# A change to a kernel

A Trainium2 kernel in raw Bass. Each change is traced through the code before it is run; then its result is given, and at the end why.

## The inputs

From the reference program:

~~~python
kernel_name = 'mk_gnn_ffn_d2_gnn_r32_c33bc7'
~~~

The reference program's inputs, by name, type and shape:

~~~text
x: float32 [3125, 256]
src: int32 [50000]
dst: int32 [50000]
edge_attr_2: float32 [50000, 2]
edge_type_16: int32 [50000]
edge_weight: float32 [50000]
L0_gnn_W_forward: float32 [64, 256]
L0_gnn_W_reverse: float32 [64, 256]
L0_gnn_attn_forward: float32 [1, 4, 64]
L0_ffn_router_w1: float32 [256, 128]
L0_ffn_router_b1: float32 [128]
L0_ffn_router_w2: float32 [128, 6]
L0_ffn_router_b2: float32 [6]
L0_ffn_expert_w1: float32 [6, 256, 256]
L0_ffn_expert_b1: float32 [6, 256]
L0_ffn_expert_w2: float32 [6, 256, 256]
L0_ffn_expert_b2: float32 [6, 256]
L0_ffn_expert_w3: float32 [6, 256, 256]
L0_ffn_expert_b3: float32 [6, 256]
L1_gnn_basis1: float32 [8, 256, 256]
L1_gnn_att1: float32 [16, 8]
L1_gnn_root1: float32 [256, 256]
L1_gnn_bias1: float32 [256]
L1_gnn_ln1_g: float32 [256]
L1_gnn_ln1_b: float32 [256]
L1_gnn_basis2: float32 [8, 256, 256]
L1_gnn_att2: float32 [16, 8]
L1_gnn_root2: float32 [256, 256]
L1_gnn_bias2: float32 [256]
L1_gnn_ln2_g: float32 [256]
L1_gnn_ln2_b: float32 [256]
L1_ffn_router_w: float32 [32, 256]
L1_ffn_router_b: float32 [32]
L1_ffn_W1: float32 [32, 256, 64]
L1_ffn_b1: float32 [32, 64]
L1_ffn_W2: float32 [32, 64, 256]
L1_ffn_b2: float32 [32, 256]
~~~

## The kernel

This version passes the check below. Parts that the changes do not touch are left out, as marked.

~~~python
from contextlib import ExitStack
import concourse.bass as bass
from concourse import mybir
ALU = mybir.AluOpType
ACT = mybir.ActivationFunctionType
AX = mybir.AxisListType
F32 = mybir.dt.float32
BF16 = mybir.dt.bfloat16
I32 = mybir.dt.int32
U32 = mybir.dt.uint32
I16 = mybir.dt.int16
P = 128
N = 3125
NT = 25
G = 5
NG = NT // G
GN = G * P
HB = GN // 2
D = 256
E = 50000
ET = (E + P - 1) // P
U = 4
GT = (ET + U - 1) // U
ETP = GT * U
NOWHERE = 4096
HEADS = 4
F = 64
C0 = F + HEADS
T0W = 2 * C0
MW = F + 1 + HEADS
S0W = HEADS * (F + 1) + 1
R = 16
B = 8
X0 = 6
# ... lines 35 to 39 left out
class Steps:
    def __init__(self, eng, sem):
        self.eng, self.sem = eng, sem
        self.before, self.n, self.turn, self.per_turn = 0, 0, None, 0
    def enter(self, turn, per_turn):
        self.before += self.n
        self.turn, self.per_turn, self.n = turn, per_turn, 0
    def leave(self, turns):
        assert self.n == self.per_turn, f"steps a turn: {self.n}"
        self.before += turns * self.per_turn
        self.turn, self.n = None, 0
    def step(self, ins):
        ins.then_inc(self.sem, 1)
        self.n += 1
        if self.turn is None:
            self.eng.wait_ge(self.sem, self.before + self.n)
        else:
            self.eng.wait_ge(self.sem, self.turn * self.per_turn + (self.before + self.n))
            self.eng.nop(nofuse=True)
def hold(eng, sem, value):
    eng.wait_ge(sem, value)
    eng.nop(nofuse=True)
def build(nc, a, out, STOP=99):
    ctx = ExitStack()
    with ctx:
        def sb(name, shape, dt=F32):
            return ctx.enter_context(nc.sbuf_tensor(name, shape, dt))
        def sem(name):
            return ctx.enter_context(nc.semaphore(name))
# ... lines 69 to 71 left out
        x_res = sb("x_res", [P, NT, D])
        region_a = sb("region_a", [P, 9216])
        region_b = sb("region_b", [P, 4096])
        region_m = sb("region_m", [P, GT * U * MW])
# ... lines 76 to 82 left out
        onehot = sb("onehot", [P, U, P])
# ... lines 84 to 104 left out
        att_cur = sb("att_cur", [P, B])
# ... lines 106 to 117 left out
        h_res = region_a[:, 0:NT * D].rearrange("p (t d) -> p t d", d=D)
        rows_bc = region_a[:, 6656:6656 + 6 * D].rearrange("p (l c d) -> p l c d", l=2, c=3)
        root = region_a[:, 8192:8192 + 4 * D].rearrange("p (l k d) -> p l k d", l=2, k=2)
        negmask = region_a[0:X1, 0:1024].bitcast(BF16)
        ohT = region_a[0:X1, 1024:1024 + GN]
        ohTb = region_a[0:X1, 1664:1664 + GN // 2].bitcast(BF16)
        xb2 = region_a[0:X1, 2048:2048 + D]
        rwT = region_a[:, 2304:2304 + 2 * X1].rearrange("p (k n) -> p k n", k=2)
        rb = region_a[:, 2368:2368 + X1]
        xb1 = region_a[:, 2400:2400 + M1]
        outs = region_a[:, 2432:2432 + G * D].rearrange("p (t d) -> p t d", d=D)
        dir_e = region_b[:, 0:2 * ETP].rearrange("p (t c) -> p t c", c=2)
        rev = region_b[:, 800:800 + U * C0].rearrange("p (j c) -> p j c", c=C0)
        rhs0 = region_b[:, 1072:1072 + U * (S0W + 1)].rearrange("p (j c) -> p j c", c=S0W + 1)
        t0s = region_b[:, 1072:1072 + G * T0W].rearrange("p (j c) -> p j c", c=T0W)
        dstT = region_b[:, 2120:2120 + 512].bitcast(I32).rearrange("p (j c) -> p j c", c=P)
# ... lines 134 to 140 stand in the diff
        at = 16384
# ... lines 142 to 148 stand in the diff
        at += 2 * GN
        xn5 = region_m[:, at:at + G * D].rearrange("p (t d) -> p t d", d=D)
        at += G * D
        xT5 = region_m[:, at:at + 2 * GN].rearrange("p (k n) -> p k n", k=2)
        at += 2 * GN
        rw1 = region_m[:, at:at + 2 * P].rearrange("p (k n) -> p k n", k=2)
        assert at + 2 * P <= GT * U * MW
        xw1 = region_m[:, 0:4096].rearrange("p (k n) -> p k n", k=2)
        xw2 = region_m[:, 4096:8192].rearrange("p (m n) -> p m n", m=M1)
        hmT = region_m[:, 8192:8192 + M1 * GN].rearrange("p (m n) -> p m n", m=M1)
        bank = [ctx.enter_context(nc.psum_tensor(f"bank{i}", [P, 512], F32)) for i in range(8)]
        meta_loaded, x_loaded, gatw_loaded, ident_loaded = map(sem, (
            "meta_loaded", "x_loaded", "gatw_loaded", "ident_loaded"))
        ffn0_loaded, small0_loaded, basis_loaded, rows_loaded, ffn1_loaded = map(sem, (
            "ffn0_loaded", "small0_loaded", "basis_loaded", "rows_loaded", "ffn1_loaded"))
        consts_done, bounds_ready, bounds_max, ranges_done, relidx_done = map(sem, (
            "consts_done", "bounds_ready", "bounds_max", "ranges_done", "relidx_done"))
        attw_done, wcat_done = map(sem, ("attw_done", "wcat_done"))
        var_ready, std_ready, xn_ready, turned, xT_ready = map(sem, (
            "var_ready", "std_ready", "xn_ready", "turned", "xT_ready"))
        t_product, t_staged, t_stored = map(sem, ("t_product", "t_staged", "t_stored"))
# ... lines 170 to 176 stand in the diff
        wrel_done = sem("wrel_done")
        rw1_loaded = sem("rw1_loaded")
        r_rootx, r_based, r_even, r_odd, r_evenout, r_oddout = [
            [sem(f"{n}{l}") for l in range(2)] for n in (
                "r_rootx", "r_based", "r_even", "r_odd", "r_evenout", "r_oddout")]
        r_stored = [[sem(f"r_stored{l}_{c}") for c in range(4)] for l in range(2)]
        e_ready, e_summed, e_read, e_var, e_std, e_posted = [
            [sem(f"{n}{l}") for l in range(2)] for n in (
                "e_ready", "e_summed", "e_read", "e_var", "e_std", "e_posted")]
        got = [[sem(f"got{l}_{j}") for j in range(U)] for l in range(3)]
        used = [[sem(f"used{l}_{j}") for j in range(U)] for l in range(3)]
        x_logits, x_oh, x_ohturned, x_ohT, x_h, x_hT, x_o, x_oread, x_stored = map(sem, (
            "x_logits", "x_oh", "x_ohturned", "x_ohT", "x_h", "x_hT", "x_o", "x_oread", "x_stored"))
        dve_step, pool_step = map(sem, ("dve_step", "pool_step"))
        x_d = a["x"].rearrange("(t p) d -> p t d", p=P)
        gat_rows = gat_table.rearrange("(t p) c -> p t c", p=P)
        rel_rows = [rel_table[l].rearrange("(t p r) d -> p t (r d)", p=P, r=R) for l in range(2)]
        out_rows = out.rearrange("(t p) d -> p t d", p=P)
        small_loads = 6 + 2 * X0
        def walk(eng, t):
            return (eng.value_load(ranges[0:1, 0, bass.ds(t, 1)], min_val=0, max_val=ET),
                    eng.value_load(ranges[0:1, 1, bass.ds(t, 1)], min_val=U, max_val=GT * U),
                    eng.value_load(ranges[0:1, 2, bass.ds(t, 1)], min_val=0, max_val=NT * GT * U))
# ... lines 200 to 203 left out
        def _(sp):
            def load(dst, src, done):
                sp.dma_start(dst, src).then_inc(done, 16)
            sp.nop().then_inc(t_stored, 16)
            for l in range(2):
# ... lines 209 to 221 stand in the diff
            load(onehot[0:F, 2:4, :], a["wr"].rearrange("f (k n) -> f k n", k=2), gatw_loaded)
            load(ring[0:F, 0, 0:HEADS], a["attn_T"], gatw_loaded)
            load(ident[:, :], a["ident"], ident_loaded)
            for e in range(X0):
                for w, name in enumerate(("ew1", "ew2", "ew3")):
                    load(ew[e][w], a[name][e].rearrange("(k p) n -> p k n", p=P), ffn0_loaded)
            load(rb1[:, :], a["rb1"].rearrange("(p o) -> p o", o=1), small0_loaded)
            load(rw2[:, :], a["rw2"], small0_loaded)
            load(rb2[:, :], a["rb2"].partition_broadcast(P), small0_loaded)
            for e in range(X0):
                load(eb1[:, e, :], a["eb1T"][:, e, :], small0_loaded)
                load(eb2[:, e, :], a["eb2T"][:, e, :], small0_loaded)
            load(eb3[:, :], a["eb3"], small0_loaded)
# ... lines 235 to 249 stand in the diff
                    load(root[:, l, :, :], a[f"root{l}"].rearrange("(k p) n -> p k n", p=P), rows_loaded)
            def store_rel(l):
                with sp.Fori(0, NT) as t:
                    for c in range(4):
                        sp.wait_ge(r_evenout[l], t * 4 + (c + 3))
                        sp.wait_ge(r_oddout[l], t * 4 + (c + 3))
                        sp.dma_start(rel_rows[l][:, bass.ds(t, 1), c * 1024:(c + 1) * 1024],
                                     stage[:, c * 1024:(c + 1) * 1024].unsqueeze(1)).then_inc(r_stored[l][c], 16)
# ... lines 258 to 261 left out
            if STOP >= 8:
                sp.wait_ge(r_based[1], NT + 1)
                load(xw1, a["xw1"].rearrange("(k p) n -> p k n", p=P), ffn1_loaded)
                load(xw2, a["xw2"].rearrange("(m p) n -> p m n", p=P), ffn1_loaded)
# ... lines 266 to 270 left out
                with sp.Fori(0, NG) as g:
                    sp.wait_ge(x_oread, g * 3 + 4)
                    sp.dma_start(out_rows[:, bass.ds(g * G, G), :], outs).then_inc(x_stored, 16)
                sp.wait_ge(x_stored, 16 * (NG + 1))
            else:
                last = {1: (s0_read, NT + 1), 3: (f_oread, NG * 21 + 1), 4: (r_based[0], NT + 1),
                        5: (e_posted[0], NT), 6: (r_based[1], NT + 1), 7: (e_posted[1], NT)}[STOP]
                sp.wait_ge(last[0], last[1])
                sp.wait_ge(small0_loaded, small_loads * 16)
                sp.wait_ge(ffn0_loaded, X0 * 3 * 16)
                srct = {4: base, 5: h_res, 6: base}
                sp.dma_start(out_rows, srct[STOP] if STOP in srct else x_res[:, :, :]).then_inc(x_stored, 16)
                sp.wait_ge(x_stored, 32)
        @block.gpsimd
        def _(pool):
# ... lines 286 to 293 left out
            pool.partition_all_reduce(xT5[:, 0, 0:2 * NT], xT5[:, 1, 0:2 * NT], P,
                                      bass.bass_isa.ReduceOp.max).then_inc(bounds_max, 1)
            def gather(l, j, table, width):
                pool.indirect_dma_start(
                    out=ring[:, j, 0:width], out_offset=None, in_=table,
                    in_offset=bass.IndirectOffsetOnAxis(ap=idx4[:, j:j + 1], axis=0)).then_inc(got[l][j], 16)
            pool.wait_ge(meta_loaded, 6 * 16)
            pool.wait_ge(t_stored, 16 * (NG + 1))
            with pool.Fori(0, GT) as i:
# ... lines 303 to 306 left out
            pool.partition_all_reduce(gmx[:, :], mx[:, :], P, bass.bass_isa.ReduceOp.max).then_inc(gmax_ready, 1)
            if STOP >= 3:
                pool.wait_ge(small0_loaded, small_loads * 16)
                steps = Steps(pool, pool_step)
                for l in range(2):
                    pool.wait_ge(basis_loaded, 16 * (l + 1))
# ... lines 313 to 326 stand in the diff
            for l in range(2):
                if STOP >= 5 + 2 * l:
# ... lines 329 to 331 left out
                    with pool.Fori(0, NT) as t:
                        lo, cnt, q0 = walk(pool, t)
                        with pool.Fori(0, cnt, U) as r:
                            for j in range(U):
                                hold(pool, e_ready[l], q0 + r + (j + 1))
                                gather(l, j, rel_table[l], D)
        @block.scalar
        def _(act):
# ... lines 340 to 347 stand in the diff
                hold(act, var_ready, k + 1)
                act.activation(std[:, :], veps[:, :], ACT.Sqrt).then_inc(std_ready, 1)
            def copy_turned(k):
                hold(act, turned, k + 2)
                act.activation(xT5[:, 0, 0:512], bank[0][:, :], ACT.Copy)
                act.activation(xT5[:, 1, 0:512], bank[2][:, :], ACT.Copy)
                act.activation(xT5[:, :, 512:GN], bank[1][:, 0:256].rearrange("p (k n) -> p k n", k=2),
                               ACT.Copy).then_inc(xT_ready, 1)
            with act.Fori(0, NG) as g:
                std_group(g)
                copy_turned(g)
            act.wait_ge(meta_loaded, 6 * 16)
            with act.Fori(0, GT) as i:
                d4 = dir_e[:, bass.ds(i * U, U), :]
                for j in range(U):
                    hold(act, got[2][j], (i + 1) * 16)
                    act.activation(rev[:, j, :], ring[:, j, C0:T0W], ACT.Copy,
                                   scale=d4[:, j, 1:2]).then_inc(g0_rev, 1)
            act.wait_ge(exp_in, 1)
# ... lines 367 to 372 stand in the diff
                            for nb in range(2):
                                hold(act, f_h1, g * (X0 * 4) + (e * 4 + m * 2 + nb + 1))
                                act.activation(h1T[:, e % 2, m, nb * HB:(nb + 1) * HB], bank[nb][:, 0:HB],
                                               ACT.Relu, bias=eb1[:, e, m:m + 1]).then_inc(f_h1T, 1)
                    def h2_out(e):
                        for m in range(2):
                            for nb in range(2):
# ... lines 380 to 387 stand in the diff
                                       bias=rb1[:, 0:1]).then_inc(f_rhT, 1)
                    h1_out(0)
# ... lines 390 to 396 left out
                    act.activation(wT[:, 0:512], bank[6][0:X0, :], ACT.Copy)
                    act.activation(wT[:, 512:GN], bank[7][0:X0, 0:P], ACT.Copy).then_inc(f_wT, 1)
# ... lines 399 to 416 stand in the diff
                    act.activation(std[:, 0:1], veps[:, 0:1], ACT.Sqrt).then_inc(e_std[l], 1)
            for l in range(2):
                if STOP >= 4 + 2 * l:
                    rel_groups(l)
                if STOP >= 5 + 2 * l:
                    seg_std(l)
# ... lines 423 to 430 stand in the diff
                    act.activation(ohT[:, 0:512], bank[3][0:X1, :], ACT.Copy)
                    act.activation(ohT[:, 512:GN], bank[1][0:X1, 256:384], ACT.Copy).then_inc(x_ohT, 1)
                    for m in range(M1):
                        for nb in range(2):
                            u = m * 2 + nb
                            hold(act, x_h, g * (2 * M1) + (u + 1))
                            act.activation(hmT[:, m, nb * HB:(nb + 1) * HB], bank[4 + u % 3][:, 0:HB], ACT.Relu,
# ... lines 438 to 451 stand in the diff
            pe.wait_ge(gatw_loaded, 5 * 16)
            for d in range(2):
                for k in range(2):
                    last = pe.matmul(bank[5][:, (d * 2 + k) * HEADS:(d * 2 + k + 1) * HEADS],
                                     onehot[0:F, 2 * d + k, :], ring[0:F, 0, 0:HEADS], start=True, stop=True)
            last.then_inc(attw_done, 1)
            pe.wait_ge(ident_loaded, 16)
# ... lines 459 to 464 stand in the diff
                            last = pe.matmul(bank[3 + half][:, i * T0W:(i + 1) * T0W],
# ... lines 466 to 470 left out
            with pe.Fori(0, NT) as t:
                lo, cnt, q0 = walk(pe, t)
# ... lines 473 to 487 stand in the diff
                            for nb in range(2):
# ... lines 489 to 495 left out
                    def h2_product(e):
                        hold(pe, f_h1T, g * (X0 * 4) + (e * 4 + 4))
                        for m in range(2):
                            for nb in range(2):
                                u = e * 4 + m * 2 + nb
                                if u >= 2:
                                    hold(pe, f_h2T, g * (X0 * 4) + (u - 1))
# ... lines 503 to 507 left out
                    def o_unit(e, pair, product):
                        u = (e + 1) * 3 + pair
                        hold(pe, f_oread, g * 21 + (max(u - 1, 0) + 1))
                        for i, j in enumerate(range(2 * pair, min(2 * pair + 2, G))):
                            last = product(bank[4 + u % 2][:, i * D:(i + 1) * D], j)
                        last.then_inc(f_o, 1)
                    def o_product(e):
                        hold(pe, f_h2T, g * (X0 * 4) + (e * 4 + 4))
                        def product(o, j):
                            for k in range(2):
                                last = pe.matmul(o, h2T[:, e % 2, k, j * P:(j + 1) * P], ew[e][2][:, k, :],
                                                 start=(k == 0), stop=(k == 1))
# ... lines 520 to 526 stand in the diff
                                             start=(k == 0), stop=(k == 1))
                        last.then_inc(f_rh, 1)
# ... lines 529 to 546 left out
                    for e in range(2, X0):
                        h1_product(e)
# ... lines 549 to 559 stand in the diff
                        for k in range(2):
                            last = pe.matmul(bank[3][:, 0:D], xT5[:, k, j * P:(j + 1) * P], root[:, l, k, :],
                                             start=(k == 0), stop=(k == 1))
                        last.then_inc(r_rootx[l], 1)
                        for c in range(4):
                            for half, (out_of, done) in enumerate(((r_evenout[l], r_even[l]),
                                                                   (r_oddout[l], r_odd[l]))):
                                hold(pe, out_of, g * (4 * G) + (j * 4 + c + 1))
                                for k in range(2):
                                    col = c * 1024 + half * 512
                                    last = pe.matmul(bank[4 + 2 * (c % 2) + half][:, :],
# ... lines 571 to 576 stand in the diff
                    hold(pe, e_read[l], t + 1)
                    zero_product(bank[0], D, True)
                    with pe.Fori(0, cnt, U) as r:
                        for j in range(U):
                            hold(pe, e_ready[l], q0 + r + (j + 1))
                            hold(pe, got[l][j], ((q0 + r) // U) * 16 + 16)
                            pe.matmul(bank[0][:, 0:D], onehot[:, j, :], ring[:, j, :], start=False, stop=False,
                                      skip_group_check=True).then_inc(used[l][j], 1)
# ... lines 585 to 592 stand in the diff
                    edge_sums(l)
# ... lines 594 to 600 stand in the diff
                            last = pe.matmul(bank[7][:, j * X1:(j + 1) * X1], xT5[:, k, j * P:(j + 1) * P],
                                             rwT[:, k, :], start=(k == 0), stop=(k == 1))
# ... lines 603 to 622 left out
                    for pair in range(3):
                        if pair == 2:
                            hold(pe, x_oread, g * 3 + 2)
                        for i, j in enumerate(range(2 * pair, min(2 * pair + 2, G))):
                            o = bank[3 + 4 * (pair % 2)][:, i * D:(i + 1) * D]
# ... lines 628 to 631 left out
                        last.then_inc(x_o, 1)
        @block.vector
# ... lines 634 to 644 stand in the diff
                steps.step(last)
                for j in range(G):
                    last = v.bn_aggr(mv[:, j, :], stats[:, j, :])
                steps.step(last)
# ... lines 649 to 654 stand in the diff
                last.then_inc(xn_ready, 1)
            v.wait_ge(meta_loaded, 6 * 16)
# ... lines 657 to 664 left out
            first = iota_n[:, :].rearrange("p (n q) -> p n q", q=P)[:, :, 0:1].broadcast_to([P, NT, 4])
            def row(x):
                return x.unsqueeze(1).broadcast_to([P, NT, 4])
# ... lines 668 to 693 left out
            while d < NT:
                steps.step(v.tensor_copy(sums[1 - cur][:, 0:d], sums[cur][:, 0:d]))
                steps.step(v.tensor_tensor(sums[1 - cur][:, d:NT], sums[cur][:, d:NT], sums[cur][:, 0:NT - d],
                                           ALU.add))
# ... lines 698 to 701 left out
            v.scalar_tensor_tensor(rel_idx[:, :], src_idx[:, 0:ETP], float(R), et_i, ALU.mult, ALU.add)
# ... lines 703 to 705 left out
            for d in range(2):
                for k in range(2):
                    last = v.tensor_copy(wcat[:, k, d * C0 + F:(d + 1) * C0],
# ... lines 709 to 717 stand in the diff
                    .then_inc(t_staged, 1)
# ... lines 719 to 725 stand in the diff
            v.wait_ge(wcat_done, 1)
            for j in range(U):
                v.tensor_copy(idx4[:, j:j + 1], src_idx[:, j:j + 1]).then_inc(used[2][j], 1)
            with v.Fori(0, GT) as i:
                next4 = src_idx[:, bass.ds(i * U + U, U)]
                m4 = msg[:, bass.ds(i * U, U), :]
                d4 = dir_e[:, bass.ds(i * U, U), :]
                for j in range(U):
                    hold(v, g0_rev, i * U + (j + 1))
                    v.scalar_tensor_tensor(m4[:, j, 0:F], ring[:, j, 0:F], d4[:, j, 0:1], rev[:, j, 0:F],
                                           ALU.mult, ALU.add)
                    v.scalar_tensor_tensor(m4[:, j, F + 1:MW], ring[:, j, F:C0], d4[:, j, 0:1], rev[:, j, F:C0],
                                           ALU.mult, ALU.add)
# ... lines 739 to 741 left out
            scores = msg[:, :, F + 1:MW]
            v.tensor_reduce(mx[:, :], scores.rearrange("p t h -> p h t"), AX.X, ALU.max).then_inc(lmax_ready, 1)
            v.wait_ge(lmax_ready, 1)
            steps.step(v.scalar_tensor_tensor(scores, scores, 0.2, scores, ALU.mult, ALU.max))
            v.wait_ge(gmax_ready, 1)
            steps.step(v.scalar_tensor_tensor(glr[:, :], gmx[:, :], 0.2, gmx[:, :], ALU.mult, ALU.max))
            v.tensor_tensor(scores, scores, glr[:, :].unsqueeze(1).broadcast_to([P, GT * U, HEADS]),
                            ALU.subtract).then_inc(exp_in, 1)
            v.wait_ge(exp_out, 1)
            heads = bank[5][:, 0:S0W - 1].rearrange("p (h c) -> p h c", h=HEADS)
            with v.Fori(0, NT) as t:
                steps.enter(t, 2)
                lo, cnt, q0 = walk(v, t)
                nodes = iota_n[:, bass.ds(t * P, P)]
# ... lines 756 to 768 stand in the diff
                steps.step(v.reciprocal(rden[:, :], den[:, :]))
                v.tensor_copy(rcnt[:, bass.ds(t, 1)], rden[:, HEADS:HEADS + 1])
                xt = x_res[:, bass.ds(t, 1), :].rearrange("p o d -> p (o d)")
                for h in range(HEADS):
                    last = v.scalar_tensor_tensor(xt[:, h * F:(h + 1) * F], heads[:, h, 0:F], rden[:, h:h + 1],
                                                  xt[:, h * F:(h + 1) * F], ALU.mult, ALU.add)
                last.then_inc(s0_read, 1)
            steps.leave(NT)
# ... lines 777 to 782 stand in the diff
                        for pair in range(3):
                            u = (e + 1) * 3 + pair
                            hold(v, f_o, g * 21 + (u + 1))
                            if e >= 0:
                                hold(v, f_oread, g * 21 + (u - 1))
                            js = range(2 * pair, min(2 * pair + 2, G))
                            if e < 0:
                                xs = x_res[:, bass.ds(g * G + js[0], len(js)), :].rearrange("p t d -> p (t d)")
                                last = v.tensor_tensor(xs, bank[4 + u % 2][:, 0:len(js) * D], xs, ALU.add)
                            else:
                                xs = x_res[:, bass.ds(g * G + js[0], len(js)), :]
                                for i, j in enumerate(js):
                                    last = v.scalar_tensor_tensor(
                                        xs[:, i, :], bank[4 + u % 2][:, i * D:(i + 1) * D],
                                        wsel[:, 0, j, e:e + 1], xs[:, i, :], ALU.mult, ALU.add)
# ... lines 798 to 804 stand in the diff
                        rb2[:, :].unsqueeze(1).broadcast_to([P, G, X0]), ALU.add))
                    steps.step(v.tensor_reduce(gate[:, :, 2:3].rearrange("p t o -> p (t o)"), lg[:, :, 0:X0],
# ... lines 807 to 810 left out
                    steps.step(v.tensor_reduce(gate[:, :, 3:4].rearrange("p t o -> p (t o)"), lg[:, :, 0:X0],
                                               AX.X, ALU.add))
                    steps.step(v.reciprocal(gate[:, :, 2:3], gate[:, :, 3:4]))
                    steps.step(v.tensor_tensor(pr[:, :, 0:X0], lg[:, :, 0:X0], each(gate[:, :, 2:3], X0), ALU.mult))
# ... lines 815 to 823 left out
                    steps.step(v.tensor_scalar(gate[:, :, 2:3], gate[:, :, 1:2], 1.0, None, ALU.add))
                    steps.step(v.reciprocal(gate[:, :, 2:3], gate[:, :, 2:3]))
                    steps.step(v.tensor_tensor(gate[:, :, 3:4], gate[:, :, 1:2], gate[:, :, 2:3], ALU.mult))
                    for c in range(2):
                        steps.step(v.tensor_tensor(
                            wsel[:, c], iota_x[:, 0:X0].unsqueeze(1).broadcast_to([P, G, X0]),
                            each(idxf[:, :, c:c + 1], X0), ALU.is_equal))
                        steps.step(v.tensor_tensor(wsel[:, c], wsel[:, c], each(gate[:, :, 2 + c:3 + c], X0), ALU.mult))
# ... lines 832 to 837 stand in the diff
            lgb = onehot[:, 0:2, :].rearrange("p a b -> p (a b)")
            def rel_groups(l):
# ... lines 840 to 851 stand in the diff
                        steps.step(v.tensor_tensor(lgb, lgb, rows_bc[:, l, 0, :], ALU.add))
                        for c in range(4):
# ... lines 854 to 856 left out
                            if c == 3:
                                v.scalar_tensor_tensor(
# ... lines 859 to 864 stand in the diff
                y, z = xn5[:, 0, :], xn5[:, 1, :]
                with v.Fori(0, NT) as t:
                    steps.enter(t, 6)
                    lo, cnt, q0 = walk(v, t)
                    nodes = iota_n[:, bass.ds(t * P, P)]
                    with v.Fori(0, cnt, U) as r:
                        d4 = dst_f[:, bass.ds(tile_of(lo, r), U)]
                        e4 = ea[:, bass.ds(tile_of(lo, r), U)]
                        i4 = rel_idx[:, bass.ds(tile_of(lo, r), U)]
                        for j in range(U):
                            hold(v, used[l][j], (q0 + r) // U + 1)
                            v.tensor_scalar(onehot[:, j, :], nodes, d4[:, j:j + 1], e4[:, j:j + 1],
                                            ALU.is_equal, ALU.mult)
                            v.tensor_copy(idx4[:, j:j + 1], i4[:, j:j + 1]).then_inc(e_ready[l], 1)
                    hold(v, e_summed[l], t + 1)
                    v.scalar_tensor_tensor(y, bank[0][:, 0:D], rcnt[:, bass.ds(t, 1)],
                                           base[:, bass.ds(t, 1), :].rearrange("p o d -> p (o d)"),
                                           ALU.mult, ALU.add).then_inc(e_read[l], 1)
# ... lines 883 to 885 left out
                    v.tensor_scalar(veps[:, 0:1], mv[:, 0, 1:2], EPS, None, ALU.add).then_inc(e_var[l], 1)
                    hold(v, e_std[l], t + 1)
                    steps.step(v.reciprocal(rstd[:, 0:1], std[:, 0:1]))
                    steps.step(v.tensor_scalar(z, y, mv[:, 0, 0:1], rstd[:, 0:1], ALU.subtract, ALU.mult))
                    steps.step(v.tensor_tensor(z, z, rows_bc[:, l, 1, :], ALU.mult))
                    steps.step(v.tensor_tensor(z, z, rows_bc[:, l, 2, :], ALU.add))
                    if l == 0:
                        v.tensor_scalar(h_res[:, bass.ds(t, 1), :].rearrange("p o d -> p (o d)"), z, 0.0, None,
                                        ALU.max).then_inc(e_posted[l], 1)
                    else:
                        xt = x_res[:, bass.ds(t, 1), :].rearrange("p o d -> p (o d)")
                        v.scalar_tensor_tensor(xt, z, 0.0, xt, ALU.max, ALU.add).then_inc(e_posted[l], 1)
                steps.leave(NT)
                v.wait_ge(e_posted[l], NT)
            for l in range(2):
                if STOP >= 4 + 2 * l:
                    if l == 0:
# ... lines 903 to 914 stand in the diff
                    for j in range(G):
# ... lines 916 to 921 left out
                    v.tensor_tensor(oh[:, :, :], iota_x[:, :].unsqueeze(1).broadcast_to([P, G, X1]),
                                    idxf[:, :, 0:1].broadcast_to([P, G, X1]), ALU.is_equal).then_inc(x_oh, 1)
                    hold(v, x_stored, (g + 1) * 16)
                    for pair in range(3):
                        hold(v, x_o, g * 3 + (pair + 1))
                        n = min(2, G - 2 * pair)
                        v.scalar_tensor_tensor(
# ... lines 929 to 931 left out
                            ALU.max, ALU.add).then_inc(x_oread, 1)
# ... lines 933 to 986 left out
~~~

## The check

Each version is built for the chip and then run in the instruction-level simulator with its race detector on. The run must end, and the outputs must be finite and agree with the reference within bounds. A version can fail by a data race, a semaphore race, a deadlock, NaN or inf, wrong values, a read of memory that it has not written, or a refusal by the build. The simulator fills memory that was never written with NaN and refuses most reads of bytes that still belong to an earlier tile. The race detector takes semaphore waits and drains, with what follows from them, as order. Queue order serves between TensorE's matmuls and transposes, except in the row-tile case below; on another engine it does not order a compute instruction's write after an earlier compute instruction's read, whatever the distance. It also counts as data races, when nothing orders them, two engines on one PSUM bank and 32-partition quadrant, reads included; two matmuls from different row tiles of one tiling mode into one bank and quadrant; and two Pool instructions in which different Q7 cores both read or both write the same 16 partitions, the cores being counted from each operand's start partition. A wait on an engine's compute instruction covers its earlier compute instructions. Most reads of SBUF or PSUM bytes last written under another tensor's name are refused, padding included.

## Change 1, to the kernel above

~~~diff
--- before.py
+++ after.py
@@ -134,7 +134,7 @@
         et_i = region_b[:, 2632:2632 + ETP].bitcast(I32)
         dst_i = region_b[:, 3028:3028 + ETP].bitcast(I32)
         wcat = region_b[:, 3424:3424 + 2 * T0W].rearrange("p (k c) -> p k c", k=2)
-        basis = region_b[:, :].rearrange("p (b k n) -> p b k n", b=B, k=2)
+        basis = [x.rearrange("p (b k n) -> p b k n", b=B, k=2) for x in (region_b[:, :], region_a[:, 0:4096])]
         stage = region_b
         msg = region_m[:, :].rearrange("p (t c) -> p t c", c=MW)
         wrel = [region_m[:, l * 8192:(l + 1) * 8192].rearrange("p (k n) -> p k n", k=2) for l in range(2)]
@@ -142,7 +142,8 @@
         base = region_m[:, at:at + NT * D].rearrange("p (t d) -> p t d", d=D)
         h1T = region_m[:, at:at + 2560].rearrange("p (s m n) -> p s m n", s=2, m=2)
         h2T = region_m[:, at + 2560:at + 5120].rearrange("p (s m n) -> p s m n", s=2, m=2)
-        wacc = region_m[:, at + 5120:at + 6144].rearrange("p (s k n) -> p s k n", s=2, k=2)
+        wacc = [x.rearrange("p (s k n) -> p s k n", s=2, k=2)
+                for x in (region_m[:, at + 5120:at + 6144], region_a[:, 4096:5120])]
         at += NT * D
         rhT = region_m[:, at:at + GN]
         wT = region_m[0:X0, at + GN:at + 2 * GN]
@@ -170,7 +171,7 @@
         g0_rev, lmax_ready, gmax_ready, exp_in, exp_out = map(sem, (
             "g0_rev", "lmax_ready", "gmax_ready", "exp_in", "exp_out"))
         s0_ready, s0_summed, s0_read = map(sem, ("s0_ready", "s0_summed", "s0_read"))
-        s0_used = [sem(f"s0_used{j}") for j in range(U)]
+        s0_used = [sem(f"s0_used{h}") for h in range(2)]
         f_rh, f_rhT, f_logits, f_softin, f_softout, f_gap, f_gapexp, f_w, f_wturned, f_wT = map(sem, (
             "f_rh", "f_rhT", "f_logits", "f_softin", "f_softout", "f_gap", "f_gapexp", "f_w", "f_wturned", "f_wT"))
         f_h1, f_h1T, f_h2, f_h2T, f_o, f_oread = map(sem, ("f_h1", "f_h1T", "f_h2", "f_h2T", "f_o", "f_oread"))
@@ -209,13 +210,13 @@
                 for c in range(4):
                     sp.nop().then_inc(r_stored[l][c], 16)
             sp.nop().then_inc(x_stored, 16)
-            load(x_res[:, :, :], x_d, x_loaded)
             load(dstT, a["dst_rows"], meta_loaded)
             load(dst_i, a["dst_t"], meta_loaded)
             load(src_idx[:, 0:ETP], a["src_t"], meta_loaded)
             load(et_i, a["et_t"], meta_loaded)
             load(ea[:, :], a["ea_t"], meta_loaded)
             load(dir_e, a["dir_t"], meta_loaded)
+            load(x_res[:, :, :], x_d, x_loaded)
             load(wcat[:, :, 0:F], a["wf_T"].rearrange("(k p) f -> p k f", p=P), gatw_loaded)
             load(wcat[:, :, C0:C0 + F], a["wr_T"].rearrange("(k p) f -> p k f", p=P), gatw_loaded)
             load(onehot[0:F, 0:2, :], a["wf"].rearrange("f (k n) -> f k n", k=2), gatw_loaded)
@@ -235,15 +236,14 @@
             for l in range(2):
                 load(att_bc[:, l, :], a[f"att{l}"].partition_broadcast(P), small0_loaded)
             with sp.Fori(0, NG) as g:
-                sp.wait_ge(t_staged, (g + 1) * 2)
+                sp.wait_ge(t_staged, g * 2 + 3)
                 sp.dma_start(gat_rows[:, bass.ds(g * G, G), :], t0s).then_inc(t_stored, 16)
             if STOP >= 2:
                 sp.wait_ge(s0_read, NT + 1)
-                load(basis, a["basis0"].rearrange("b (k p) n -> p b k n", p=P), basis_loaded)
+                load(basis[0], a["basis0"].rearrange("b (k p) n -> p b k n", p=P), basis_loaded)
                 load(rw1, a["rw1"].rearrange("(k p) n -> p k n", p=P), rw1_loaded)
-                sp.wait_ge(wrel_done, R)
-                load(basis, a["basis1"].rearrange("b (k p) n -> p b k n", p=P), basis_loaded)
                 sp.wait_ge(f_oread, NG * 21 + 1)
+                load(basis[1], a["basis1"].rearrange("b (k p) n -> p b k n", p=P), basis_loaded)
                 for l in range(2):
                     for c, name in enumerate(("bias", "ln_g", "ln_b")):
                         load(rows_bc[:, l, c, :], a[f"{name}{l}"].partition_broadcast(P), rows_loaded)
@@ -313,14 +313,16 @@
                     with pool.Fori(0, R) as r:
                         steps.enter(r, 2 * B - 1)
                         steps.step(pool.tensor_copy(att_cur[:, :], att_bc[:, l, bass.ds(r * B, B)]))
-                        steps.step(pool.tensor_scalar(wacc[:, 0], basis[:, 0], att_cur[:, 0:1], None, ALU.mult))
+                        def product(o, b):
+                            return pool.tensor_tensor(o, basis[l][:, b], att_cur[:, b:b + 1].unsqueeze(1)
+                                                      .broadcast_to([P, 2, D]), ALU.mult)
+                        steps.step(product(wacc[l][:, 0], 0))
                         for b in range(1, B):
-                            steps.step(pool.tensor_scalar(wacc[:, 1], basis[:, b], att_cur[:, b:b + 1], None,
-                                                          ALU.mult))
+                            steps.step(product(wacc[l][:, 1], b))
                             if b < B - 1:
-                                steps.step(pool.tensor_tensor(wacc[:, 0], wacc[:, 0], wacc[:, 1], ALU.add))
+                                steps.step(pool.tensor_tensor(wacc[l][:, 0], wacc[l][:, 0], wacc[l][:, 1], ALU.add))
                             else:
-                                pool.tensor_tensor(wrel[l][:, :, bass.ds(r * D, D)], wacc[:, 0], wacc[:, 1],
+                                pool.tensor_tensor(wrel[l][:, :, bass.ds(r * D, D)], wacc[l][:, 0], wacc[l][:, 1],
                                                    ALU.add).then_inc(wrel_done, 1)
                                 hold(pool, wrel_done, r + (l * R + 1))
                     steps.leave(R)
@@ -340,8 +342,8 @@
             for l in range(2):
                 for j in range(U):
                     act.nop().then_inc(used[l][j], 1)
-            for j in range(U):
-                act.nop().then_inc(s0_used[j], 1)
+            for h in range(2):
+                act.nop().then_inc(s0_used[h], 1)
             for l in range(2):
                 act.nop().then_inc(r_evenout[l], 2)
             def std_group(k):
@@ -367,6 +369,8 @@
             act.activation(msg[:, :, F + 1:MW], msg[:, :, F + 1:MW], ACT.Exp).then_inc(exp_out, 1)
             if STOP >= 2:
                 act.wait_ge(small0_loaded, small_loads * 16)
+                std_group(NG)
+                copy_turned(NG)
                 with act.Fori(0, NG) as g:
                     def h1_out(e):
                         for m in range(2):
@@ -380,8 +384,6 @@
                                 hold(act, f_h2, g * (X0 * 4) + (e * 4 + m * 2 + nb + 1))
                                 act.activation(h2T[:, e % 2, m, nb * HB:(nb + 1) * HB], bank[2 + nb][:, 0:HB],
                                                ACT.Relu, bias=eb2[:, e, m:m + 1]).then_inc(f_h2T, 1)
-                    std_group(g + NG)
-                    copy_turned(g + NG)
                     for nb in range(2):
                         hold(act, f_rh, g * 2 + (nb + 1))
                         act.activation(rhT[:, nb * HB:(nb + 1) * HB], bank[6 + nb][:, 0:HB], ACT.Relu,
@@ -399,18 +401,22 @@
                     for e in range(2, X0):
                         h1_out(e)
                         h2_out(e - 1)
+                    std_group(g + (NG + 1))
                     h2_out(X0 - 1)
+                    copy_turned(g + (NG + 1))
             def rel_groups(l):
                 with act.Fori(0, NG) as g:
-                    if l == 0:
-                        std_group(g + 2 * NG)
-                    copy_turned(g + (2 + l) * NG)
+                    if l == 1:
+                        copy_turned(g + (3 * NG + 1))
                     for j in range(G):
                         for c in range(4):
                             hold(act, r_even[l], g * (4 * G) + (j * 4 + c + 1))
                             hold(act, r_stored[l][c], g * (16 * G) + (j + 1) * 16)
                             act.activation(stage[:, c * 1024:c * 1024 + 512], bank[4 + 2 * (c % 2)][:, :],
                                            ACT.Copy).then_inc(r_evenout[l], 1)
+                    if l == 0:
+                        std_group(g + (2 * NG + 1))
+                        copy_turned(g + (2 * NG + 1))
             def seg_std(l):
                 with act.Fori(0, NT) as t:
                     hold(act, e_var[l], t + 1)
@@ -423,8 +429,8 @@
             if STOP >= 8:
                 act.wait_ge(ffn1_loaded, 7 * 16)
                 with act.Fori(0, NG) as g:
-                    std_group(g + 3 * NG)
-                    copy_turned(g + 4 * NG)
+                    std_group(g + (3 * NG + 1))
+                    copy_turned(g + (4 * NG + 1))
                     hold(act, x_ohturned, g + 1)
                     act.activation(ohTb[:, 0:512], bank[3][0:X1, :], ACT.Copy)
                     act.activation(ohTb[:, 512:GN], bank[1][0:X1, 256:384], ACT.Copy).then_inc(x_ohT, 1)
@@ -438,14 +444,15 @@
                                            bias=xb1[:, m:m + 1]).then_inc(x_hT, 1)
         @block.tensor
         def _(pe):
-            def turn_group(k):
+            def turn_group(k, wait=True):
                 hold(pe, xn_ready, k + 1)
                 for j in range(G):
                     for h in range(2):
                         o = bank[2 * h][:, j * P:(j + 1) * P] if j < 4 else bank[1][:, h * P:(h + 1) * P]
                         last = pe.transpose(o, xn5[:, j, h * P:(h + 1) * P], ident[:, :])
                 last.then_inc(turned, 1)
-                hold(pe, xT_ready, k + 1)
+                if wait:
+                    hold(pe, xT_ready, k + 1)
             def zero_product(dst, width, start):
                 return pe.matmul(dst[:, 0:width], zeros[:, 0:P], zeros[:, 0:width], start=start, stop=not start,
                                  skip_group_check=True)
@@ -459,6 +466,7 @@
             pe.wait_ge(wcat_done, 1)
             with pe.Fori(0, NG) as g:
                 turn_group(g)
+                hold(pe, t_staged, g * 2 + 1)
                 for half, tiles in ((0, (0, 1, 2)), (1, (3, 4))):
                     for i, j in enumerate(tiles):
                         for k in range(2):
@@ -473,15 +481,18 @@
                 hold(pe, s0_read, t + 1)
                 zero_product(bank[5], S0W, True)
                 with pe.Fori(0, cnt, U) as r:
-                    for j in range(U):
-                        hold(pe, s0_ready, q0 + r + (j + 1))
-                        pe.matmul(bank[5][:, 0:S0W], onehot[:, j, :], rhs0[:, j, 0:S0W], start=False, stop=False,
-                                  skip_group_check=True).then_inc(s0_used[j], 1)
+                    for h in range(2):
+                        hold(pe, s0_ready, q0 + r + (2 * h + 2))
+                        for j in (2 * h, 2 * h + 1):
+                            last = pe.matmul(bank[5][:, 0:S0W], onehot[:, j, :], rhs0[:, j, 0:S0W],
+                                             start=False, stop=False, skip_group_check=True)
+                        last.then_inc(s0_used[h], 1)
                 zero_product(bank[5], S0W, False).then_inc(s0_summed, 1)
             if STOP >= 2:
                 pe.wait_ge(ffn0_loaded, X0 * 3 * 16)
                 pe.wait_ge(small0_loaded, small_loads * 16)
                 pe.wait_ge(rw1_loaded, 16)
+                turn_group(NG)
                 with pe.Fori(0, NG) as g:
                     def h1_product(e):
                         for m in range(2):
@@ -520,7 +531,7 @@
                             return last
                         for pair in range(3):
                             o_unit(e, pair, product)
-                    turn_group(g + NG)
+                    hold(pe, xT_ready, g + (NG + 1))
                     for nb in range(2):
                         for k in range(2):
                             last = pe.matmul(bank[6 + nb][:, 0:HB], rw1[:, k, :], xT5[:, k, nb * HB:(nb + 1) * HB],
@@ -549,11 +560,16 @@
                         h2_product(e - 1)
                         o_product(e - 2)
                     h2_product(X0 - 1)
+                    hold(pe, f_h2T, g * (X0 * 4) + (X0 * 4 - 1))
+                    turn_group(g + (NG + 1), wait=False)
                     o_product(X0 - 2)
                     o_product(X0 - 1)
             def rel_groups(l):
                 with pe.Fori(0, NG) as g:
-                    turn_group(g + (2 + l) * NG)
+                    if l == 0:
+                        hold(pe, xT_ready, g + (2 * NG + 1))
+                    else:
+                        turn_group(g + (3 * NG + 1))
                     for j in range(G):
                         n1 = g * G + (j + 1)
                         hold(pe, r_based[l], n1)
@@ -571,6 +587,10 @@
                                                      xT5[:, k, j * P:(j + 1) * P], wrel[l][:, k, col:col + 512],
                                                      start=(k == 0), stop=(k == 1))
                                 last.then_inc(done, 1)
+                    if l == 0:
+                        turn_group(g + (2 * NG + 1), wait=False)
+                if l == 0:
+                    pe.wait_ge(xT_ready, 3 * NG + 1)
             def edge_sums(l):
                 with pe.Fori(0, NT) as t:
                     lo, cnt, q0 = walk(pe, t)
@@ -585,8 +605,8 @@
                     zero_product(bank[0], D, False).then_inc(e_summed[l], 1)
             for l in range(2):
                 if STOP >= 4 + 2 * l:
+                    pe.wait_ge(wrel_done, (l + 1) * R)
                     if l == 0:
-                        pe.wait_ge(wrel_done, 2 * R)
                         pe.wait_ge(rows_loaded, 8 * 16)
                     rel_groups(l)
                 if STOP >= 5 + 2 * l:
@@ -594,7 +614,7 @@
             if STOP >= 8:
                 pe.wait_ge(ffn1_loaded, 7 * 16)
                 with pe.Fori(0, NG) as g:
-                    turn_group(g + 4 * NG)
+                    turn_group(g + (4 * NG + 1))
                     hold(pe, x_oread, g * 3 + 1)
                     for j in range(G):
                         for k in range(2):
@@ -634,11 +654,11 @@
         def _(dve):
             steps = Steps(dve, dve_step)
             v = dve
-            for one in (turned, s0_read, f_oread, r_based[0], r_based[1], e_read[0], e_read[1], x_oread):
+            for one in (t_staged, turned, s0_read, f_oread, r_based[0], r_based[1], e_read[0], e_read[1], x_oread):
                 v.nop().then_inc(one, 1)
             for l in range(2):
                 v.nop().then_inc(r_oddout[l], 2)
-            def norm_group(g, k, ks):
+            def norm_group(g, k, ks, read=None, count=None):
                 hold(v, turned, k + 1)
                 for j in range(G):
                     last = v.bn_stats(stats[:, j, :], x_res[:, bass.ds(g * G + j, 1), :].rearrange("p o d -> p (o d)"))
@@ -649,6 +669,8 @@
                 v.tensor_scalar(veps[:, :], mv[:, :, 1], EPS, None, ALU.add).then_inc(var_ready, 1)
                 hold(v, std_ready, ks + 1)
                 steps.step(v.reciprocal(rstd[:, :], std[:, :]))
+                if read is not None:
+                    hold(v, read, count)
                 for j in range(G):
                     last = v.tensor_scalar(xn5[:, j, :], x_res[:, bass.ds(g * G + j, 1), :].rearrange(
                         "p o d -> p (o d)"), mv[:, j, 0:1], rstd[:, j:j + 1], ALU.subtract, ALU.mult)
@@ -709,9 +731,7 @@
                                          bank[5][:, (d * 2 + k) * HEADS:(d * 2 + k + 1) * HEADS])
             last.then_inc(wcat_done, 1)
             v.wait_ge(x_loaded, 16)
-            with v.Fori(0, NG) as g:
-                steps.enter(g, 3)
-                norm_group(g, g, g)
+            def stage_table(g):
                 hold(v, t_stored, (g + 1) * 16)
                 hold(v, t_product, g * 2 + 1)
                 v.tensor_copy(t0s[:, 0:3, :], bank[3][:, 0:3 * T0W].rearrange("p (j c) -> p j c", c=T0W))\
@@ -719,7 +739,13 @@
                 hold(v, t_product, g * 2 + 2)
                 v.tensor_copy(t0s[:, 3:5, :], bank[4][:, 0:2 * T0W].rearrange("p (j c) -> p j c", c=T0W))\
                     .then_inc(t_staged, 1)
-            steps.leave(NG)
+            norm_group(0, 0, 0)
+            with v.Fori(0, NG - 1) as g:
+                steps.enter(g, 3)
+                norm_group(g + 1, g + 1, g + 1)
+                stage_table(g)
+            steps.leave(NG - 1)
+            stage_table(NG - 1)
             v.memset(msg[:, :, F:F + 1], 1.0)
             v.wait_ge(t_stored, (NG + 1) * 16)
             v.memset(rhs0[:, :, S0W - 1:S0W], 1.0)
@@ -756,13 +782,16 @@
                 with v.Fori(0, cnt, U) as r:
                     m4 = msg[:, bass.ds(tile_of(lo, r), U), :]
                     d4 = dst_f[:, bass.ds(tile_of(lo, r), U)]
-                    for j in range(U):
-                        hold(v, s0_used[j], (q0 + r) // U + 1)
-                        v.tensor_scalar(onehot[:, j, :], nodes, d4[:, j:j + 1], None, ALU.is_equal)
-                        v.tensor_tensor(rhs0[:, j, 0:S0W - 1].rearrange("p (h c) -> p h c", h=HEADS),
-                                        m4[:, j, 0:F + 1].unsqueeze(1).broadcast_to([P, HEADS, F + 1]),
-                                        m4[:, j, F + 1:MW].unsqueeze(2).broadcast_to([P, HEADS, F + 1]),
-                                        ALU.mult).then_inc(s0_ready, 1)
+                    turn = v.snap((q0 + r) // U + 1)
+                    for h in range(2):
+                        js = slice(2 * h, 2 * h + 2)
+                        hold(v, s0_used[h], turn)
+                        for j in (2 * h, 2 * h + 1):
+                            v.tensor_scalar(onehot[:, j, :], nodes, d4[:, j:j + 1], None, ALU.is_equal)
+                        v.tensor_tensor(rhs0[:, js, 0:S0W - 1].rearrange("p j (h c) -> p j h c", h=HEADS),
+                                        m4[:, js, 0:F + 1].unsqueeze(2).broadcast_to([P, 2, HEADS, F + 1]),
+                                        m4[:, js, F + 1:MW].unsqueeze(3).broadcast_to([P, 2, HEADS, F + 1]),
+                                        ALU.mult).then_inc(s0_ready, 2)
                 hold(v, s0_summed, t + 1)
                 v.tensor_scalar(den[:, 0:HEADS], heads[:, :, F], 1e-10, None, ALU.add)
                 steps.step(v.tensor_scalar(den[:, HEADS:HEADS + 1], bank[5][:, S0W - 1:S0W], 1.0, None, ALU.add))
@@ -777,6 +806,7 @@
             v.wait_ge(s0_read, NT + 1)
             if STOP >= 2:
                 v.wait_ge(small0_loaded, small_loads * 16)
+                norm_group(0, NG, NG)
                 with v.Fori(0, NG) as g:
                     steps.enter(g, 18)
                     def o_read(e):
@@ -798,7 +828,6 @@
                             last.then_inc(f_oread, 1)
                     def each(x, n):
                         return x.broadcast_to([P, G, n])
-                    norm_group(g, g + NG, g + NG)
                     hold(v, f_logits, g + 1)
                     steps.step(v.tensor_tensor(
                         lg[:, :, 0:X0], bank[3][:, 0:G * 8].rearrange("p (j c) -> p j c", c=8)[:, :, 0:X0],
@@ -832,6 +861,8 @@
                     v.tensor_tensor(wsel[:, 0], wsel[:, 0], wsel[:, 1], ALU.add).then_inc(f_w, 1)
                     hold(v, f_w, g + 1)
                     for e in range(-1, X0):
+                        if e == X0 - 2:
+                            norm_group((g + 1) % NG, g + (NG + 1), g + (NG + 1))
                         o_read(e)
                 steps.leave(NG)
                 v.wait_ge(f_oread, NG * 21 + 1)
@@ -840,12 +871,11 @@
                 with v.Fori(0, NG) as g:
                     steps.enter(g, (3 if l == 0 else 0) + 2 * G)
                     if l == 0:
-                        norm_group(g, g + 2 * NG, g + 2 * NG)
                         hold(v, xn_ready, g + (2 * NG + 1))
                     else:
-                        hold(v, turned, g + (3 * NG + 1))
+                        hold(v, turned, g + (3 * NG + 2))
                         v.tensor_copy(xn5[:, :, :], h_res[:, bass.ds(g * G, G), :]).then_inc(xn_ready, 1)
-                        hold(v, xn_ready, g + (3 * NG + 1))
+                        hold(v, xn_ready, g + (3 * NG + 2))
                     for j in range(G):
                         hold(v, r_rootx[l], g * G + (j + 1))
                         steps.step(v.tensor_tensor(lgb, bank[3][:, 0:D], xn5[:, j, :], ALU.add))
@@ -859,6 +889,8 @@
                                     base[:, bass.ds(g * G + j, 1), :].rearrange("p o d -> p (o d)"), b[:, D:2 * D],
                                     rcnt[:, bass.ds(g * G + j, 1)], lgb, ALU.mult, ALU.add).then_inc(r_based[l], 1)
                             v.tensor_copy(stage[:, c * 1024 + 512:(c + 1) * 1024], b[:, :]).then_inc(r_oddout[l], 1)
+                    if l == 0:
+                        norm_group((g + 1) % NG, g + (2 * NG + 1), g + (2 * NG + 1), r_based[0], g * G + (G + 1))
                 steps.leave(NG)
                 v.wait_ge(r_based[l], NT + 1)
             def edge_sums(l):
@@ -903,12 +935,14 @@
                         v.wait_ge(rows_loaded, 8 * 16)
                     rel_groups(l)
                 if STOP >= 5 + 2 * l:
+                    if l == 0:
+                        v.wait_ge(wrel_done, 2 * R)
                     edge_sums(l)
             if STOP >= 8:
                 v.wait_ge(ffn1_loaded, 7 * 16)
                 with v.Fori(0, NG) as g:
                     steps.enter(g, 7)
-                    norm_group(g, g + 4 * NG, g + 3 * NG)
+                    norm_group(g, g + (4 * NG + 1), g + (3 * NG + 1))
                     hold(v, x_logits, g + 1)
                     steps.step(v.tensor_tensor(lg[:, :, :], bank[7][:, 0:G * X1].rearrange("p (j c) -> p j c", c=X1),
                                                rb.unsqueeze(1).broadcast_to([P, G, X1]), ALU.add))
~~~

### Trace

1. The diff, in order.
- `basis` becomes two views: region_b 0:4096 and region_a 0:4096. `wacc` becomes two: region_m 21504:22528 and region_a 4096:5120.
- `s0_used` shrinks from four semaphores to two.
- SP: `x_res` loads after the meta loads, the `t_staged` wait becomes g*2+3, and basis1 moves behind `f_oread` instead of `wrel_done`.
- Pool: `tensor_scalar` products become `tensor_tensor` with a broadcast `att_cur`.
- ACT and PE: group turns shift one group ahead in FFN and rel 0, on banks 0-2, xn5 and xT5. PE gains waits on `t_staged`, `f_h2T` and `wrel_done`.
- DVE: a `t_staged` nop, `norm_group` with `read`, a pipelined table phase, paired stage-0 work with `snap`, and a `wrel_done` wait before `edge_sums(0)`.

2. Does region_a have room and order for basis[1] and wacc[1]? `h_res` is 0:6400, `rows_bc` starts at 6656 and `root` at 8192. The six experts' weights total 6*3*512 = 9216 columns, so they probably fill region_a, though their declaration is left out. The load follows `sp.wait_ge(f_oread, NG * 21 + 1)`, when every expert product has been read. `h_res` is first written in `edge_sums(0)`, behind `v.wait_ge(wrel_done, 2 * R)`.

3. wacc[0] and basis[0] are reused as `base` and `stage` in rel 0. PE waits `wrel_done` 16 before any rel product, and ACT and DVE write only after PE's products. Pool increments 16 after its last l=0 read, so that reuse is ordered.

4. Pool operands: `att_cur[:, b:b+1].unsqueeze(1)` is [P,1,1], broadcast to [P,2,256]. basis gives 8*2*256 = 4096 and wacc gives 2*2*256 = 1024. Steps per turn: 1+1+7+6 = 15 = 2B-1.

5. Table phase. `t_staged` starts at 1. PE's product 0 waits 1; product 1 waits 3, after both copies of group 0. SP waits 3, then 5, up to 11; DVE ends at 1+10 = 11. DVE norm(g+1) holds `turned` g+2, which PE supplies after turn g. ACT's copy g holds g+2, behind PE's product g-1, so xT5 is not overwritten early. Steps: 3 outside, then four turns of 3. The final `stage_table(4)` waits `t_product` 10, so `msg` may overwrite xn5 and xT5 afterwards.

6. Stage 0. Slots 0,1 belong to h=0 and 2,3 to h=1. The first turn holds `s0_used[h]` at 1 (nop); the next needs 2. DVE adds 2 per pair, and PE waits q0+r+2 and +4. One increment after the pair covers both onehot writes. The product is [P,2,4,65] on all operands: three free dimensions, which fits the `s3s3d3_tt` form the Trainium skill names in its page on DVE scalar operands. The matmul increment comes after both reads.

7. FFN counts. Before it `turned` is 6, and norm(0,5,5) holds 6. After turn 5, `turned` is 7. In trip g=0 DVE's norm k=6 holds 7, PE turn 6 waits `xn_ready` 7, and ACT's copy holds 8. At g=4, k=10: DVE holds 11 and ACT 12. Does PE deadlock in h2(5)? Units 22 and 23 need ACT's h2_out(5), behind `std_group`, whose `var_ready` needs only o_read(3). PE issued o(3) before h2(5), so there is no cycle.

8. Banks at that turn: `f_h1T` 24 frees 0 and 1. `f_h2T` g*24+23 covers u=22, the last read of bank 2. The next trip's h1 and rh follow `xT_ready` g+6, which also covers ACT's u=23 read of bank 3. The norm reads the next group's x_res, while o_read(4) and o_read(5) write group g.

9. Is bank 4 free at rel 0? PE's last o_unit waits only for reads up to u=18, and `xT_ready` 11 does not cover reads 19 and 20. However, PE also waits `rows_loaded` 128, whose DMAs SP issues after `f_oread` 106. That closes it.

10. Rel 0: PE holds `xT_ready` 11..15, and turns k=11..15 make `turned` 13..17. The norm's xn5 write waits `r_based[0]` g*5+6, after DVE's own reads. PE waits 16 before bank 0 in the edge sums. Rel 1 holds `turned` 17 and `xn_ready` 17; the last FFN holds 22 and `std_ready` 17. All agree.

11. Back to the wait removed from SP. Both loads increment one semaphore by 16: `load(basis[0], ..., basis_loaded)` and `load(basis[1], ..., basis_loaded)`. Pool waits `basis_loaded, 16 * (l + 1)`, so 16 for l=0. Formerly `sp.wait_ge(wrel_done, R)` stood between them, and `wrel_done` 16 proved that Pool had passed its wait for 16. Now only `f_oread` 106 does. Does 106 imply the first load landed?

12. FFN waits `ffn0_loaded`, `small0_loaded` and `rw1_loaded`. The rw1 load follows basis0 on SP, but the Trainium skill's page on DMA says completion is not FIFO per issuing engine, and warns that a 16-count can be filled by another DMA's early completions when two in flight share a semaphore. DVE, ACT and PE meet no `wrel_done` wait in the printed FFN, and Pool's `gmax_ready` comes before its basis wait. So no printed chain runs from Pool's wait for 16, or from basis0's landing, to SP's second load. Several left-out FFN lines concern gating; nothing printed suggests they name `basis_loaded`.

13. Thus Pool's wait for 16 can be met by increments of either load, and basis1's increments are not ordered with it. In simulated time basis0 lands long before FFN ends, so values would be right, but a detector working on order rather than time sees the gap. Elsewhere loads sharing a semaphore are waited for in total, or each later DMA follows the earlier wait, as with `t_stored`.

14. Weighing: buffers, banks, counts and shapes close. The one open place is `basis_loaded` at 16 with both loads able to raise it. It depends on no particular schedule if the detector goes by order. The forecast is a semaphore race; the remaining doubt is whether the detector credits same-queue DMAs with order.

Verdict before the run: it fails with a semaphore race (chance of passing: 24 in 100).

### Result

The version passed the check.

## Why change 1 passed

A near version failed with a data race:

~~~text
PsumBankConflict: PSUM bank conflict (core 0): PE WRITE(bank0) and the earlier Activation READ(bank0) both use PSUM bank 0, partitions 0-31, and nothing orders them: the earlier instruction is Activation instruction #825 and engine PE is only synchronized with Activation instructions through #824.
Prior Instruction I-1197 : ACT Activation out=[dt.float32@region_m_set+25344:[[27048, 128], [1, 512]]] in=[dt.float32@bank0_set:[[512, 128], [1, 512]], 0, 1, 0] func=ActivationFunctionType.Copy 
[cut]
~~~

From that version to this one:

~~~diff
--- before.py
+++ after.py
@@ -590,4 +590,6 @@
                     if l == 0:
                         turn_group(g + (2 * NG + 1), wait=False)
+                if l == 0:
+                    pe.wait_ge(xT_ready, 3 * NG + 1)
             def edge_sums(l):
                 with pe.Fori(0, NT) as t:
~~~

The easiest place to break was the last transposed group of `rel_groups(0)`. `turn_group(g + (2 * NG + 1), wait=False)` ends trip g=4 with turn 15. ACT's `copy_turned` for it reads banks 0, 2 and 1 and raises `xT_ready` to 16. The loop's own hold is `g + (2 * NG + 1)`, at most 15. PE next enters `edge_sums(0)`, where `zero_product(bank[0], D, True)` writes bank 0 after `hold(pe, e_read[l], t + 1)`, which the nop meets at t=0.

Only `pe.wait_ge(xT_ready, 3 * NG + 1)`, that is 16, orders that write. The increment sits on the third copy, and a wait covers the engine's earlier instructions, so the bank 0 read is included.

The near version lacks that wait. Its message names PE's write of bank0 against ACT's Copy at `region_m_set+25344`, which is xT5 (16384+6400+1280+1280 = 25344). PE was synchronized only through #824, and the read is #825. Before the change, every `turn_group` ended with `hold(pe, xT_ready, k + 1)`.

The deciding rule is that two engines on one PSUM bank and quadrant need an order. It is stated by the check, by the message and by the Trainium skill's page on PSUM.

The trace in hindsight. The forecast was wrong. Step 10 had met the real risk and closed it with the right line. Steps 11 to 14 then let `basis_loaded` decide.

They assumed that the detector gives no credit along SP's queue. The printed code offers a path: `load(rw1, ..., rw1_loaded)` follows `load(basis[0], ...)` on SP, PE waits `rw1_loaded` before FFN, and SP's second basis load waits `f_oread` 106. If same-queue completion counts, basis0 precedes basis1's increments. That this explains the pass is likely, not shown. Step 14 named this doubt but still ranked the race first.

For the chip, the skill's DMA page says completion is not FIFO per issuing engine, so the pass does not prove that order. The passing version still has this pattern. Basis0 would have to stay in flight through all of FFN for the count to mislead; not run. The recounted numbers of steps 7 to 10 hold.

To carry over. When a consumer's wait is deferred so that work runs one group ahead, check that the final group's read is waited for before the next phase writes the same PSUM bank. A shared DMA semaphore whose loads lie a whole phase apart is weak ground for forecasting a checker failure when waits on later DMAs of that queue stand between them.
